# A change to a kernel

A Trainium2 kernel in Tile for eight cores. Each change is traced through the code before it is run; then its result is given, and at the end why.

## The inputs

From the reference program:

~~~python
kernel_name = 'mk_decoder_preln_d1_seqx_r4_df42ec'
~~~

The reference program's inputs, by name, type and shape, before any split over the cores:

~~~text
x: bfloat16 [32, 128, 256]
ctx_1024: bfloat16 [32, 128, 256]
L0_attn_Wq: bfloat16 [256, 256]
L0_attn_Wk: bfloat16 [256, 256]
L0_attn_Wv: bfloat16 [256, 256]
L0_attn_Wo: bfloat16 [256, 256]
L0_xattn_Wi_w: bfloat16 [8, 768]
L0_xattn_Wi_b: bfloat16 [8]
L0_xattn_Wf_w: bfloat16 [8, 768]
L0_xattn_Wf_b: bfloat16 [8]
L0_xattn_gn_w: bfloat16 [256]
L0_xattn_gn_b: bfloat16 [256]
L0_ffn_router_w: bfloat16 [256, 16]
L0_ffn_router_b: bfloat16 [16]
L0_ffn_w1: bfloat16 [16, 256, 512]
L0_ffn_b1: bfloat16 [16, 512]
L0_ffn_w2: bfloat16 [16, 512, 256]
L0_ffn_b2: bfloat16 [16, 256]
~~~

## The kernel

This version passes the check below.

~~~python
import contextlib
import math
import concourse.bass as bass
import concourse.tile as tile
from concourse import mybir
BF = mybir.dt.bfloat16
F32 = mybir.dt.float32
ACT = mybir.ActivationFunctionType
OP = mybir.AluOpType
AX = mybir.AxisListType
NB = 4
D = 256
H = 8
HD = 32
E = 16
INNER = 512
TAU = HD ** 0.5
NEG = -1.0e30
CAP = 256
NS = 1024
NT = NS // 128
YW = 2 * CAP + NS
def input_shard_spec():
    ax = ("core_a", "core_b", "hbm")
    return {"x": (ax, None, None), "ctx_1024": (ax, None, None)}
def kernel(tc, ins, outs):
    nc = tc.nc
    x, ctx = ins["x"], ins["ctx_1024"]
    out = outs[0]
    with (
        tc.sbuf_pool(name="const", bufs=1) as cp,
        tc.sbuf_pool(name="wts", bufs=1) as wp,
        tc.sbuf_pool(name="keep", bufs=1) as kp,
                tc.psum_pool(name="pf", bufs=5) as pf,
        tc.psum_pool(name="pn", bufs=2) as pn,
        tc.psum_pool(name="pa", bufs=1) as pa,
    ):
        front = contextlib.ExitStack()
        fp = front.enter_context(tc.sbuf_pool(name="front", bufs=1))
        fs = front.enter_context(tc.sbuf_pool(name="fwork", bufs=2))
        def ptile(shape, dt, name):
            return pf.tile(shape, dt, tag="f", name=name)
        x_sb = fp.tile([128, NB, D], BF, name="x_sb")
        ctx_sb = fp.tile([128, NB, D], BF, name="ctx_sb")
        wrow = fp.tile([128, 4, 2, D], BF, name="wrow")
        nc.sync.dma_start(out=x_sb[:, 0:2, :], in_=x[0:2].rearrange("b s d -> s b d"))
        names = ["L0_attn_Wq", "L0_attn_Wk", "L0_attn_Wv", "L0_attn_Wo"]
        nc.scalar.dma_start(out=x_sb[:, 2:4, :], in_=x[2:4].rearrange("b s d -> s b d"))
        for i in range(2):
            nc.sync.dma_start(out=wrow[:, i], in_=ins[names[i]][:].rearrange("(g p) d -> p g d", p=128))
        nc.scalar.preload_act_table_set("natural_log_exp_and_others")
        nc.scalar.dma_start(out=ctx_sb[:], in_=ctx[:].rearrange("b s d -> s b d"))
        for i in range(2, 4):
            nc.sync.dma_start(out=wrow[:, i], in_=ins[names[i]][:].rearrange("(g p) d -> p g d", p=128))
        grow = fp.tile([8, 2, 768], BF, name="grow")
        nc.sync.dma_start(out=grow[:, 0, :], in_=ins["L0_xattn_Wi_w"][:, :])
        nc.sync.dma_start(out=grow[:, 1, :], in_=ins["L0_xattn_Wf_w"][:, :])
        brow8 = cp.tile([2, 8], BF, name="brow8")
        nc.sync.dma_start(out=brow8[0:1], in_=ins["L0_xattn_Wi_b"][:].rearrange("(o h) -> o h", o=1))
        nc.sync.dma_start(out=brow8[1:2], in_=ins["L0_xattn_Wf_b"][:].rearrange("(o h) -> o h", o=1))
        gnw = fp.tile([128, D], BF, name="gnw")
        gnb = fp.tile([128, D], BF, name="gnb")
        nc.sync.dma_start(out=gnb[:], in_=ins["L0_xattn_gn_b"][:].partition_broadcast(128))
        nc.sync.dma_start(out=gnw[:], in_=ins["L0_xattn_gn_w"][:].partition_broadcast(128))
        rb = cp.tile([128, E], BF, name="rb")
        nc.sync.dma_start(out=rb[:], in_=ins["L0_ffn_router_b"][:].partition_broadcast(128))
        rw = cp.tile([128, 2, E], BF, name="rw")
        nc.sync.dma_start(out=rw[:], in_=ins["L0_ffn_router_w"][:].rearrange("(k p) e -> p k e", p=128))
        b1row = cp.tile([128, 128], BF, name="b1row")
        nc.gpsimd.memset(b1row[64:128], 0.0)
        nc.sync.dma_start(out=b1row[0:64], in_=ins["L0_ffn_b1"][:].rearrange("e (m p) -> (e m) p", p=128))
        b2sb = cp.tile([16, D], BF, name="b2sb")
        nc.sync.dma_start(out=b2sb[:], in_=ins["L0_ffn_b2"][:, :])
        w1 = wp.tile([128, E, 2, INNER], BF, name="w1")
        w2 = wp.tile([128, E, 4, D], BF, name="w2")
        for e in range(0, E, 2):
            nc.sync.dma_start(out=w1[:, e:e + 2], in_=ins["L0_ffn_w1"][e:e + 2].rearrange("e (k p) i -> p e k i", p=128))
            nc.sync.dma_start(out=w2[:, e:e + 2], in_=ins["L0_ffn_w2"][e:e + 2].rearrange("e (k p) i -> p e k i", p=128))
        ident = cp.tile([128, 128], BF, name="ident")
        nc.gpsimd.memset(ident[:], 0.0)
        nc.gpsimd.affine_select(out=ident[:], in_=ident[:], compare_op=OP.not_equal, fill=1.0, base=0, pattern=[[-1, 128]], channel_multiplier=1)
        bmask = fp.tile([128, 2, 8, 16], BF, name="bmask")
        nc.gpsimd.memset(bmask[:], 0.0)
        nc.gpsimd.affine_select(out=bmask[:], in_=bmask[:], compare_op=OP.is_ge, fill=NEG, base=0, pattern=[[0, 2], [-16, 8], [0, 16]], channel_multiplier=1)
        nc.gpsimd.affine_select(out=bmask[:], in_=bmask[:], compare_op=OP.is_ge, fill=NEG, base=15, pattern=[[0, 2], [16, 8], [0, 16]], channel_multiplier=-1)
        epsT = cp.tile([128, 1], F32, name="epsT")
        nc.vector.memset(epsT[:], 1e-5)
        ctxM = fp.tile([128, 2, 4, NB, 128], BF, name="ctxM")
        gpad = fp.tile([128, 2, NB, 6, 128], BF, name="gpad")
        nc.gpsimd.memset(gpad[:], 0.0)
        nc.vector.memset(ctxM[:], 0.0)
        ones = fp.tile([128, 128], F32, name="ones")
        nc.vector.memset(ones[:], 1.0)
        identf = fp.tile([128, 128], F32, name="identf")
        nc.gpsimd.tensor_copy(identf[:], ident[:])
        cmask = fp.tile([128, 128], BF, name="cmask")
        nc.gpsimd.memset(cmask[:], 0.0)
        nc.gpsimd.affine_select(out=cmask[:], in_=cmask[:], compare_op=OP.is_ge, fill=NEG, base=0, pattern=[[1, 128]], channel_multiplier=-1)
        iden3 = fp.tile([128, NB, 4, 8], BF, name="iden3")
        nc.gpsimd.memset(iden3[:], 0.0)
        nc.gpsimd.affine_select(out=iden3[:], in_=iden3[:], compare_op=OP.not_equal, fill=1.0, base=0, pattern=[[-32, NB], [-8, 4], [-1, 8]], channel_multiplier=1)
        sel1 = cp.tile([128, NB, 8], BF, name="sel1")
        nc.gpsimd.tensor_tensor(out=sel1[:], in0=iden3[:, :, 0, :], in1=iden3[:, :, 1, :], op=OP.add)
        nc.gpsimd.tensor_tensor(out=sel1[:], in0=sel1[:], in1=iden3[:, :, 2, :], op=OP.add)
        seln = cp.tile([128, NB, 8], BF, name="seln")
        nc.gpsimd.tensor_scalar(seln[:], sel1[:], -1.0, None, op0=OP.mult)
        pmc = cp.tile([128, 4], F32, name="pmc")
        nc.vector.tensor_reduce(out=pmc[:], in_=iden3[:].rearrange("p b c h -> p c b h"), axis=AX.XY, op=OP.add)
        pm = cp.tile([128, 2], F32, name="pm")
        nc.vector.tensor_scalar(pm[:, 0:1], pmc[:, 0:1], -1.0, None, op0=OP.add)
        nc.vector.tensor_scalar(pm[:, 1:2], pmc[:, 2:3], -1.0, None, op0=OP.mult)
        brow = cp.tile([2, NB * 4, 8], BF, name="brow")
        nc.gpsimd.tensor_copy(brow[:], brow8[:].unsqueeze(1).to_broadcast([2, NB * 4, 8]))
        i1 = fp.tile([128, CAP], F32, name="i1")
        nc.gpsimd.iota(i1[:], pattern=[[1, CAP]], base=1, channel_multiplier=0, allow_small_or_imprecise_dtypes=True)
        iota1 = cp.tile([128, CAP], BF, name="iota1")
        nc.gpsimd.tensor_copy(iota1[:], i1[:])
        iotaS = cp.tile([32, NS], F32, name="iotaS")
        nc.gpsimd.iota(iotaS[:], pattern=[[1, NS]], base=0, channel_multiplier=0, allow_small_or_imprecise_dtypes=True)
        slot1 = cp.tile([128, NT], F32, name="slot1")
        nc.gpsimd.iota(slot1[:], pattern=[[128, NT]], base=1, channel_multiplier=1, allow_small_or_imprecise_dtypes=True)
        onesB = cp.tile([128, 128], BF, name="onesB")
        nc.gpsimd.memset(onesB[:], 1.0)
        triS = cp.tile([128, 128], BF, name="triS")
        nc.gpsimd.memset(triS[:], 1.0)
        nc.gpsimd.affine_select(out=triS[:], in_=triS[:], compare_op=OP.is_gt, fill=0.0, base=0, pattern=[[1, 128]], channel_multiplier=-1)
        rmask = cp.tile([128, NB, E], F32, name="rmask")
        nc.gpsimd.memset(rmask[:], 1.0)
        nc.gpsimd.memset(rmask[:, :, 0:1], 0.0)
        lgx = kp.tile([128, NB, E + 4], F32, name="lgx")
        nc.gpsimd.memset(lgx[:, :, E:E + 4], -3.0e38)
        mkx = kp.tile([128, NB, E + 1], BF, name="mkx")
        wx = kp.tile([128, NB, E + 1], BF, name="wx")
        gx = kp.tile([128, NB, E + 1], BF, name="gx")
        for t in (mkx, wx, gx):
            nc.gpsimd.memset(t[:, :, 0:1], 0.0)
        tg = kp.tile([128, NB, 3, 32], BF, name="tg")
        nc.gpsimd.memset(tg[:], 0.0)
        WT = fp.tile([128, 4, 2, D], BF, name="WT")
        def wtrans(i, eng):
            pt = ptile([128, 2, 2, 128], BF, "pt")
            for kd in range(2):
                for g in range(2):
                    nc.tensor.transpose(pt[:, kd, g], wrow[:, i, g, kd * 128:(kd + 1) * 128], ident[:])
            eng(WT[:, i].rearrange("p k d -> p (k d)"), pt[:].rearrange("p k g o -> p (k g o)"))
        def rstd(var, n, bias=None, scale=1.0, tag="ln"):
            ln = fs.tile([128, n], F32, tag=tag + "l", name="ln", bufs=4)
            nc.scalar.activation(ln[:], var, ACT.Ln, bias=(bias if bias is not None else 0.0), scale=scale)
            rs = fs.tile([128, n], F32, tag=tag + "r", name="rs", bufs=4)
            nc.scalar.activation(rs[:], ln[:], ACT.Exp, scale=-0.5)
            return rs
        def stats(src, mv):
            st = fs.tile([128, 6], F32, tag="st", name="st", bufs=4)
            nc.vector.bn_stats(out=st[:], in_=src)
            nc.vector.bn_aggr(out=mv, in_=st[:])
        def transpose2(src, dst, eng):
            pt = ptile([128, 2, 128], BF, "pt")
            for k in range(2):
                nc.tensor.transpose(pt[:, k], src[:, k * 128:(k + 1) * 128], ident[:])
            eng(dst, pt[:])
        vcopy = nc.vector.tensor_copy
        acopy = nc.scalar.copy
        hnT = fp.tile([128, 2, NB, 128], BF, name="hnT")
        obf = kp.tile([128, NB, D], BF, name="obf")
        x1 = fp.tile([128, NB, D], F32, name="x1")
        x1g = fp.tile([128, NB, D], F32, name="x1g")
        xn = fp.tile([128, NB, D], BF, name="xn")
        qn = fp.tile([128, NB, D], BF, name="qn")
        xnT = [fp.tile([128, 2, 128], BF, name=f"xnT{b}") for b in range(NB)]
        qnT = [fp.tile([128, 2, 128], BF, name=f"qnT{b}") for b in range(NB)]
        mv1 = kp.tile([128, NB, 2], F32, name="mv1")
        mv2 = kp.tile([128, NB, 2], F32, name="mv2")
        BS = range(NB)
        vaug = fp.tile([128, NB, H, HD + 2], BF, name="vaug")
        ctxT = fp.tile([128, 2, NB, 128], BF, name="ctxT")
        gbias = cp.tile([128, 2], F32, name="gbias")
        def ctx_t(b):
            transpose2(ctx_sb[:, b], ctxT[:, :, b, :], vcopy if b % 2 else acopy)
        def ctx_m():
            for q in range(4):
                (nc.vector if q < 2 else nc.gpsimd).tensor_copy(ctxM[32 * q:32 * q + 32, :, q], ctxT[32 * q:32 * q + 32])
        def ctx_v():
            nc.gpsimd.memset(vaug[:, :, :, HD:HD + 2], 1.0)
            vm = fs.tile([128, NB * H], F32, name="vm")
            nc.vector.tensor_reduce(out=vm[:], in_=ctx_sb[:].rearrange("p b (h d) -> p (b h) d", d=HD), axis=AX.X, op=OP.add)
            vms = fs.tile([128, NB * H], F32, name="vms")
            nc.vector.tensor_scalar(vms[:], vm[:], 1.0 / HD, None, op0=OP.mult)
            nc.gpsimd.tensor_tensor(
                out=vaug[:, :, :, 0:HD].rearrange("p b h d -> p (b h) d"),
                in0=ctx_sb[:].rearrange("p b (h d) -> p (b h) d", d=HD),
                in1=vms[:].unsqueeze(2).to_broadcast([128, NB * H, HD]), op=OP.subtract)
        def gate_w():
            for g in range(2):
                pt = ptile([128, 6, 8], BF, "pt")
                for c6 in range(6):
                    nc.tensor.transpose(pt[:, c6], grow[:, g, c6 * 128:(c6 + 1) * 128], ident[0:8, 0:8])
                gts8 = fs.tile([128, 6, 8], BF, tag="gts8", name="gts8")
                acopy(gts8[:], pt[:])
                for b in BS:
                    (vcopy if b % 2 else acopy)(gpad[:, g, b, :, 32 * b:32 * b + 32].rearrange("p c (r h) -> p c r h", h=8), gts8[:].unsqueeze(2).to_broadcast([128, 6, 4, 8]))
            pt = ptile([128, 128], BF, "pt")
            nc.tensor.transpose(pt[:, 64:66], brow[:].rearrange("o a h -> o (a h)"), ident[0:2, 0:2])
            acopy(gbias[:], pt[:, 64:66])
        for p in range(2):
            for b in (2 * p, 2 * p + 1):
                stats(x_sb[:, b, :], mv1[:, b])
            rs = rstd(mv1[:, 2 * p:2 * p + 2, 1], 2, bias=epsT[:], tag="ln1")
            for b in (2 * p, 2 * p + 1):
                nc.vector.tensor_scalar(xn[:, b], x_sb[:, b, :], mv1[:, b, 0:1], rs[:, b % 2:b % 2 + 1], op0=OP.subtract, op1=OP.mult)
        wtrans(0, vcopy)
        wtrans(1, acopy)
        for b in BS:
            transpose2(xn[:, b], xnT[b][:], acopy)
        qks, P, rsum, vts, ots = {}, {}, {}, {}, {}
        for b in BS:
            qk = ptile([128, 2, D], F32, "qk")
            for k in range(2):
                nc.tensor.matmul(qk[:], lhsT=xnT[b][:, k], rhs=WT[:, 0:2, k, :], start=(k == 0), stop=(k == 1))
            qks[b] = fs.tile([128, 2, D], BF, tag="qks", name="qks", bufs=4)
            (acopy if b % 2 == 0 else vcopy)(qks[b][:], qk[:])
        wtrans(2, vcopy)
        for b in BS:
            ctx_t(b)
        for b in BS:
            z = ptile([128, 2, 128], F32, "z")
            nc.tensor.matmul(z[:], lhsT=ident[:], rhs=bmask[:].rearrange("p g a c -> p g (a c)"), start=True, stop=False)
            for g in range(2):
                nc.tensor.matmul(z[:, g], lhsT=qks[b][:, 1, g * 128:(g + 1) * 128], rhs=qks[b][:, 0, g * 128:(g + 1) * 128], start=False, stop=(g == 1))
            nm = fs.tile([128, 2], F32, tag="nm", name="nm", bufs=4)
            nc.vector.tensor_reduce(out=nm[:], in_=z[:], axis=AX.X, op=OP.max)
            nms = fs.tile([128, 2], F32, tag="nms", name="nms", bufs=4)
            nc.vector.tensor_scalar(nms[:], nm[:], -0.25, None, op0=OP.mult)
            P[b] = fs.tile([128, 2, 128], BF, tag="P", name="P", bufs=4)
            ssum = fs.tile([128, 2], F32, tag="ssum", name="ssum", bufs=4)
            for g in range(2):
                nc.scalar.activation(P[b][:, g], z[:, g], ACT.Exp, bias=nms[:, g:g + 1], scale=0.25, accum_out=ssum[:, g:g + 1])
            rsum[b] = fs.tile([128, 2], F32, tag="rsum", name="rsum", bufs=4)
            nc.vector.reciprocal(rsum[b][:], ssum[:])
        for b in BS:
            vt = ptile([128, 2, 128], F32, "vt")
            for g in range(2):
                for k in range(2):
                    nc.tensor.matmul(vt[:, g], lhsT=WT[:, 2, k, g * 128:(g + 1) * 128], rhs=xnT[b][:, k], start=(k == 0), stop=(k == 1))
            vts[b] = fs.tile([128, 2, 128], BF, tag="vts", name="vts", bufs=4)
            nc.vector.tensor_tensor(out=vts[b][:], in0=vt[:], in1=rsum[b][:].unsqueeze(2).to_broadcast([128, 2, 128]), op=OP.mult)
        wtrans(3, acopy)
        gate_w()
        ctx_v()
        ctx_m()
        for b in BS:
            ot = ptile([128, 2, 128], F32, "ot")
            for g in range(2):
                nc.tensor.matmul(ot[:, g], lhsT=P[b][:, g], rhs=vts[b][:, g], start=True, stop=True)
            ots[b] = fs.tile([128, 2, 128], BF, tag="ots", name="ots", bufs=4)
            acopy(ots[b][:], ot[:])
        for b in BS:
            yy = ptile([128, D], F32, "yy")
            for g in range(2):
                nc.tensor.matmul(yy[:], lhsT=ots[b][:, g], rhs=WT[:, 3, g, :], start=(g == 0), stop=(g == 1))
            nc.vector.tensor_tensor(out=x1[:, b], in0=yy[:], in1=x_sb[:, b, :], op=OP.add)
            stats(x1[:, b], mv2[:, b])
        gi = pn.tile([128, 2, 256], F32, tag="n", name="gi")
        for g in range(2):
            for b in BS:
                for c6 in range(2, 6):
                    nc.tensor.matmul(gi[:, g, 0:128], lhsT=gpad[:, g, b, c6, :], rhs=ctxT[:, c6 % 2, b, :], start=(g == 0 and b == 0 and c6 == 2), stop=False)
        for p in range(2):
            rs = rstd(mv2[:, 2 * p:2 * p + 2, 1], 2, bias=epsT[:], tag="ln2")
            for bb in (2 * p, 2 * p + 1):
                nc.vector.tensor_scalar(qn[:, bb], x1[:, bb], mv2[:, bb, 0:1], rs[:, bb % 2:bb % 2 + 1], op0=OP.subtract, op1=OP.mult)
        for b in BS:
            nc.gpsimd.tensor_tensor(out=x1g[:, b], in0=x1[:, b], in1=gnb[:], op=OP.add)
            transpose2(qn[:, b], qnT[b][:], vcopy if b % 2 else acopy)
        for g in (1, 0):
            for b in BS:
                for c6 in range(2):
                    nc.tensor.matmul(gi[:, g, 0:128], lhsT=gpad[:, g, b, c6, :], rhs=qnT[b][:, c6], start=False, stop=(g == 0 and b == NB - 1 and c6 == 1))
        gif, gii = gi[:, 1, 0:128], gi[:, 0, 0:128]
        R = 128
        fa = fs.tile([R, 128], F32, tag="fa", name="fa", bufs=1)
        nc.scalar.activation(fa[:], gif, ACT.Abs, bias=gbias[:, 1:2])
        nc.scalar.activation(fa[:], fa[:], ACT.Exp, scale=-1.0)
        nc.scalar.activation(fa[:], fa[:], ACT.Ln, bias=1.0)
        fm = fs.tile([R, 128], F32, tag="fm", name="fm", bufs=1)
        nc.vector.tensor_scalar(fm[:], gif, gbias[:, 1:2], 0.0, op0=OP.add, op1=OP.min)
        ls = fs.tile([R, 128], F32, tag="ls", name="ls", bufs=1)
        nc.vector.tensor_tensor(out=ls[:], in0=fm[:], in1=fa[:], op=OP.subtract)
        cs = fs.tile([R, 128], F32, tag="cs", name="cs", bufs=1)
        nc.vector.tensor_tensor_scan(out=cs[:], data0=ones[:], data1=ls[:], initial=0.0, op0=OP.mult, op1=OP.add)
        ng = fs.tile([R, 128], F32, tag="ng", name="ng", bufs=1)
        nc.vector.scalar_tensor_tensor(out=ng[:], in0=cs[:], scalar=gbias[:, 0:1], in1=gii, op0=OP.subtract, op1=OP.subtract)
        nmx = fs.tile([R, 128], F32, tag="nmx", name="nmx", bufs=1)
        nc.vector.tensor_tensor_scan(out=nmx[:], data0=ones[:], data1=ng[:], initial=3.0e38, op0=OP.mult, op1=OP.min)
        def split(src, nme, eng):
            hi = fs.tile([R, 128], BF, tag=nme + "hi", name="hi", bufs=1)
            eng.tensor_copy(hi[:], src[:])
            t = fs.tile([R, 128], F32, tag=nme + "t", name="t", bufs=1)
            nc.vector.scalar_tensor_tensor(out=t[:], in0=hi[:], scalar=pm[:, 0:1], in1=src[:], op0=OP.mult, op1=OP.add)
            u = fs.tile([R, 128], BF, tag=nme + "u", name="u", bufs=1)
            eng.tensor_copy(u[:], t[:])
            s = fs.tile([R, 128], BF, tag=nme + "s", name="s", bufs=1)
            nc.vector.scalar_tensor_tensor(out=s[:], in0=u[:], scalar=pm[:, 1:2], in1=t[:], op0=OP.mult, op1=OP.add)
            return s
        gs = split(ng, "g", nc.gpsimd)
        ms = split(nmx, "m", nc.vector)
        dd = fs.tile([R, 128], F32, tag="dd", name="dd", bufs=1)
        nc.gpsimd.tensor_tensor(out=dd[:], in0=nmx[:], in1=cs[:], op=OP.subtract)
        dtp = ptile([128, R], F32, "dtp")
        nc.tensor.transpose(dtp[:], dd[:], identf[:])
        emT = fs.tile([128, NB, 8], F32, tag="em", name="em", bufs=1)
        nc.scalar.activation(emT[:], dtp[:].rearrange("p (b c h) -> p b c h", b=NB, c=4)[:, :, 0, :], ACT.Exp)
        nc.gpsimd.tensor_scalar(emT[:], emT[:], TAU, None, op0=OP.mult)
        x2 = kp.tile([128, NB, D], F32, name="x2")
        hn = kp.tile([128, NB, D], BF, name="hn")
        mv3 = kp.tile([128, NB, 2], F32, name="mv3")
        numS = fp.tile([128, NB, H, HD + 2], F32, name="numS")
        def xa_ep():
            work = [(b, hh) for b in BS for hh in range(2)]
            eps, sts, cts, num = {}, {}, {}, {}
            def ep_mm(b, hh):
                ep = ptile([128, 4, 128], F32, "ep")
                nc.tensor.matmul(ep[:], lhsT=ident[:], rhs=cmask[:].unsqueeze(1).to_broadcast([128, 4, 128]), start=True, stop=False)
                nc.tensor.matmul(ep[:], lhsT=gs[:], rhs=seln[:, b, hh * 4:hh * 4 + 4].unsqueeze(2).to_broadcast([128, 4, 128]), start=False, stop=False)
                for q in range(4):
                    nc.tensor.matmul(ep[:, q], lhsT=sel1[:, b, hh * 4 + q:hh * 4 + q + 1].to_broadcast([128, 128]), rhs=ms[:], start=False, stop=(q == 3))
                dm = fs.tile([128, 4, 128], BF, tag="dm", name="dm", bufs=4)
                nc.scalar.activation(dm[:], ep[:], ACT.Exp)
                eps[(b, hh)] = dm
            def st_mm(b, hh):
                st = ptile([128, 4, 128], F32, "stp")
                for q in range(4):
                    nc.tensor.matmul(st[:, q], lhsT=ctxM[:, hh, q, b, :], rhs=qnT[b][:, hh], start=True, stop=True)
                ct = fs.tile([128, 4, 128], BF, tag="ct", name="ct", bufs=4)
                nc.vector.tensor_tensor(out=ct[:], in0=st[:], in1=eps.pop((b, hh))[:], op=OP.mult)
                cts[(b, hh)] = ct
            def num_mm(b, hh):
                if hh == 0:
                    numt = pn.tile([128, 2, 256], F32, tag="n", name="num")
                    num[b] = numt[:].rearrange("p a b -> p (a b)")[:, 0:H * (HD + 2)].rearrange("p (h d) -> p h d", h=H)
                ct = cts.pop((b, hh))
                for q in range(4):
                    nc.tensor.matmul(num[b][:, hh * 4 + q], lhsT=ct[:, q], rhs=vaug[:, b, hh * 4 + q, :], start=True, stop=True)
                if hh == 1:
                    acopy(numS[:, b], num.pop(b))
            for i in range(len(work) + 3):
                if i < len(work):
                    ep_mm(*work[i])
                if 1 <= i <= len(work):
                    st_mm(*work[i - 1])
                if i >= 3:
                    num_mm(*work[i - 3])
        def norm():
            st = {}
            for p in range(2):
                bs = slice(2 * p, 2 * p + 2)
                num = numS[:, bs, :, 0:HD]
                dn = numS[:, bs, :, HD]
                sq = fs.tile([128, 2, H, HD], F32, tag="sq", name="sq")
                nc.scalar.activation(sq[:], num, ACT.Square)
                den = fs.tile([128, 2, H], F32, tag="den", name="den")
                nc.vector.scalar_tensor_tensor(out=den[:], in0=dn, scalar=-1.0, in1=emT[:, bs], op0=OP.mult, op1=OP.max)
                nc.vector.tensor_tensor(out=den[:], in0=dn, in1=den[:], op=OP.max)
                nc.vector.tensor_scalar(den[:], den[:], TAU * 1e-6, (HD * 1e-5) ** 0.5, op0=OP.add, op1=OP.mult)
                n2 = fs.tile([128, 2, H], F32, tag="n2", name="n2")
                nc.vector.tensor_tensor(out=n2[:], in0=den[:], in1=den[:], op=OP.mult)
                var = fs.tile([128, 2, H], F32, tag="var", name="var")
                nc.vector.tensor_reduce(out=var[:], in_=sq[:], axis=AX.X, op=OP.add)
                v2 = fs.tile([128, 2 * H], F32, tag="v2", name="v2")
                nc.vector.tensor_tensor(out=v2[:], in0=var[:].rearrange("p a h -> p (a h)"), in1=n2[:].rearrange("p a h -> p (a h)"), op=OP.add)
                st[p] = rstd(v2[:], 2 * H, scale=1.0 / HD, tag="gn")
            t2s = {}
            for p in range(2):
                bs = slice(2 * p, 2 * p + 2)
                num = numS[:, bs, :, 0:HD]
                t1 = fs.tile([128, 2, D], BF, tag="t1", name="t1")
                nc.vector.tensor_tensor(out=t1[:].rearrange("p a (h d) -> p a h d", h=H), in0=num, in1=st[p][:].rearrange("p (a h) -> p a h", a=2).unsqueeze(3).to_broadcast([128, 2, H, HD]), op=OP.mult)
                t2 = fs.tile([128, 2, D], BF, tag="t2", name="t2")
                nc.vector.tensor_tensor(out=t2[:], in0=t1[:], in1=gnw[:].unsqueeze(1).to_broadcast([128, 2, D]), op=OP.mult)
                t2s[p] = t2
                nc.gpsimd.tensor_tensor(out=x2[:, 2 * p], in0=t2[:, 0], in1=x1g[:, 2 * p], op=OP.add)
                nc.vector.tensor_tensor(out=x2[:, 2 * p + 1], in0=t2[:, 1], in1=x1g[:, 2 * p + 1], op=OP.add)
            for p in range(2):
                bs = slice(2 * p, 2 * p + 2)
                for b in (2 * p + 1, 2 * p):
                    stats(x2[:, b], mv3[:, b])
                st[p] = rstd(mv3[:, bs, 1], 2, bias=epsT[:], tag="ln3")
            for b in BS:
                nc.vector.tensor_scalar(hn[:, b], x2[:, b], mv3[:, b, 0:1], st[b // 2][:, b % 2:b % 2 + 1], op0=OP.subtract, op1=OP.mult)
                transpose2(hn[:, b], hnT[:, :, b, :], acopy)
        def router():
            rl = ptile([128, NB, E], F32, "rl")
            for b in BS:
                for k in range(2):
                    nc.tensor.matmul(rl[:, b], lhsT=hnT[:, k, b, :], rhs=rw[:, k], start=(k == 0), stop=(k == 1))
            lg = lgx[:, :, 0:E]
            nc.vector.tensor_tensor(out=lg, in0=rl[:], in1=rb[:].unsqueeze(1).to_broadcast([128, NB, E]), op=OP.add)
            t8 = fs.tile([128, NB, 8], F32, tag="t8", name="t8")
            for b in BS:
                nc.vector.max(out=t8[:, b], in_=lgx[:, b, 0:E])
            ee = fs.tile([128, NB, E], F32, tag="ee", name="ee")
            nc.vector.tensor_tensor(out=ee[:], in0=lg, in1=t8[:, :, 0:1].to_broadcast([128, NB, E]), op=OP.subtract)
            nc.scalar.activation(ee[:], ee[:], ACT.Exp)
            nc.vector.memset(t8[:, :, 4:8], -3.0e38)
            lr = fs.tile([128, NB, E + 4], F32, tag="lr", name="lr")
            for b in BS:
                nc.vector.match_replace(out=lr[:, b], in_to_replace=t8[:, b], in_values=lgx[:, b], imm_value=3.0e38)
            mk = mkx[:, :, 1:E + 1]
            nc.vector.tensor_tensor(out=mk, in0=lg, in1=lr[:, :, 0:E], op=OP.not_equal)
            rk = ptile([128, NB, E], F32, "rk")
            for h in range(2):
                a, b = 2 * h, 2 * h + 1
                nc.tensor.matmul(rk[:, a], lhsT=triS[:], rhs=mkx[:, a, 1:E + 1], start=(h == 0), stop=False)
                nc.tensor.matmul(rk[:, b], lhsT=triS[:], rhs=mkx[:, b, 1:E + 1], start=False, stop=False)
                nc.tensor.matmul(rk[:, b], lhsT=onesB[:], rhs=mkx[:, a, 1:E + 1], start=False, stop=(h == 1))
            nc.vector.scalar_tensor_tensor(out=wx[:, :, 1:E + 1], in0=rk[:], scalar=1.0, in1=mk, op0=OP.add, op1=OP.mult)
            cinc = fs.tile([128, NB, E], F32, tag="cinc", name="cinc")
            nc.vector.tensor_tensor_scan(out=cinc[:].rearrange("p b e -> p (b e)"), data0=rmask[:].rearrange("p b e -> p (b e)"), data1=mkf(mk), initial=0.0, op0=OP.mult, op1=OP.add)
            cex = fs.tile([128, NB, 2, E], BF, tag="cex", name="cex")
            nc.vector.tensor_tensor(out=cex[:], in0=cinc[:].unsqueeze(2).to_broadcast([128, NB, 2, E]), in1=mk.unsqueeze(2).to_broadcast([128, NB, 2, E]), op=OP.subtract)
            rp = ptile([128, 2, 2, E], F32, "rp")
            for h in range(2):
                for t in range(2):
                    b = 2 * h + t
                    nc.tensor.matmul(rp[0:1, h, 0], lhsT=onesB[:, 0:1], rhs=mkx[:, b, 1:E + 1], start=(h == 0 and t == 0), stop=False)
                    nc.tensor.matmul(rp[0:1, h, 1], lhsT=onesB[:, 0:1], rhs=cex[:, b, 0], start=False, stop=(h == 1 and t == 1))
            nc.vector.tensor_scalar(cnt[:, 0], rp[0:1, :, 0], 1.0, None, op0=OP.max)
            nc.vector.tensor_scalar(cnt[:, 1], rp[0:1, :, 1], float(CAP), None, op0=OP.add)
            op_ = ptile([32, 4], F32, "op")
            for h in range(2):
                for t in range(2):
                    b = 2 * h + t
                    nc.tensor.matmul(op_[:, h:h + 1], lhsT=cex[:, b].rearrange("p r e -> p (r e)"), rhs=onesB[:, 0:1], start=(h == 0 and t == 0), stop=False)
                    nc.tensor.matmul(op_[0:16, 2 + h:3 + h], lhsT=mkx[:, b, 0:E], rhs=onesB[:, 0:1], start=False, stop=(h == 1 and t == 1))
            nc.vector.tensor_copy(offc[:], op_[:, 0:2])
            nc.vector.tensor_copy(cnc[:], op_[0:16, 2:4])
            nc.vector.tensor_tensor(out=tg[:, :, 0, 0:E], in0=wx[:, :, 1:E + 1], in1=wx[:, :, 0:E], op=OP.subtract)
            cc = fs.tile([128, NB, E], F32, tag="cc", name="cc")
            nc.vector.tensor_tensor(out=cc[:], in0=mk, in1=ee[:], op=OP.mult)
            cs4 = fs.tile([128, NB], F32, tag="cs4", name="cs4")
            nc.vector.tensor_reduce(out=cs4[:], in_=cc[:], axis=AX.X, op=OP.add)
            rc = fs.tile([128, NB], F32, tag="rc", name="rc")
            nc.vector.reciprocal(rc[:], cs4[:])
            nc.vector.tensor_tensor(out=gx[:, :, 1:E + 1], in0=cc[:], in1=rc[:].unsqueeze(2).to_broadcast([128, NB, E]), op=OP.mult)
            gd = fs.tile([128, NB, E], F32, tag="gd", name="gd")
            nc.gpsimd.tensor_tensor(out=gd[:], in0=gx[:, :, 1:E + 1], in1=gx[:, :, 0:E], op=OP.subtract)
            nc.gpsimd.tensor_copy(tg[:, :, 1, 0:E], gd[:])
            nc.gpsimd.tensor_tensor(out=tg[:, :, 1, E:2 * E], in0=gd[:], in1=tg[:, :, 1, 0:E], op=OP.subtract)
            nc.gpsimd.tensor_copy(tg[:, :, 2, 0:E], gx[:, :, 1:E + 1])
        def mkf(mk):
            m = fs.tile([128, NB, E], F32, tag="mkf", name="mkf")
            nc.gpsimd.tensor_copy(m[:], mk)
            return m[:].rearrange("p b e -> p (b e)")
        cnt = kp.tile([1, 2, 2, E], mybir.dt.int32, name="cnt")
        offc = kp.tile([32, 2], F32, name="offc")
        cnc = kp.tile([16, 2], BF, name="cnc")
        xa_ep()
        norm()
        router()
        front.close()
        back = contextlib.ExitStack()
        mp = back.enter_context(tc.sbuf_pool(name="moe", bufs=1))
        sp = back.enter_context(tc.sbuf_pool(name="mwork", bufs=2))
        PE_, ACT_ = mybir.EngineType.PE, mybir.EngineType.Activation
        Lm = {}
        LT = [mp.tile([128, NT, CAP], BF, name=f"LT{h}") for h in range(2)]
        S1 = [mp.tile([32, NS], BF, name=f"S1{h}") for h in range(2)]
        wgt = [mp.tile([32, 3, CAP], BF, name=f"wgt{h}") for h in range(2)]
        locs = [mp.tile([128, NT], F32, name=f"locs{h}") for h in range(2)]
        ysT = [mp.tile([128, 2, YW], BF, name=f"ysT{h}") for h in range(2)]
        every = [mp.tile([128, 8, 2 * D], BF, name=f"every{h}") for h in range(2)]
        accp = {}
        def build_L(h, g):
            Lm[(h, g)] = sp.tile([128, 2, 4, CAP], BF, tag="Lm", name="Lm", bufs=6)
            for t in range(2):
                nc.vector.tensor_tensor(
                    out=Lm[(h, g)][:, t], in0=iota1[:].unsqueeze(1).to_broadcast([128, 4, CAP]),
                    in1=wx[:, 2 * h + t, 1 + 4 * g:5 + 4 * g].unsqueeze(2).to_broadcast([128, 4, CAP]), op=OP.is_equal)
        def prep_T(h):
            tp = ptile([32, 3, 2, 128], BF, "tp")
            for t in range(2):
                for k in range(3):
                    nc.tensor.transpose(tp[:, k, t], tg[:, 2 * h + t, k], ident[:])
            vcopy(wgt[h][:].rearrange("p k c -> p (k c)"), tp[:].rearrange("p k t c -> p (k t c)"))
            nc.vector.tensor_scalar(S1[h][:], iotaS[:], offc[:, h:h + 1], None, op0=OP.is_ge)
            lp = ptile([128, NT], F32, "lp")
            for s in range(NT):
                nc.tensor.matmul(lp[:, s:s + 1], lhsT=S1[h][0:16, s * 128:(s + 1) * 128], rhs=cnc[:, h:h + 1], start=(s == 0), stop=(s == NT - 1))
            nc.vector.scalar_tensor_tensor(out=locs[h][:], in0=lp[:], scalar=-1.0, in1=slot1[:], op0=OP.mult, op1=OP.add)
            accp[h] = pa.tile([128, 2, D], F32, tag="a", name="accp")
            for t in range(2):
                nc.tensor.matmul(accp[h][:, t], lhsT=wgt[h][0:16, 2, t * 128:(t + 1) * 128], rhs=b2sb[:], start=(t == 0), stop=False)
        def build_LT(h, s2):
            V = ptile([128, 2, CAP], F32, "V")
            G = ptile([128, 2, CAP], F32, "G")
            for i in range(2):
                s = 2 * s2 + i
                nc.tensor.matmul(V[:, i], lhsT=S1[h][0:16, s * 128:(s + 1) * 128], rhs=wgt[h][0:16, 0], start=(i == 0), stop=(i == 1))
            for i in range(2):
                s = 2 * s2 + i
                nc.tensor.matmul(G[:, i], lhsT=S1[h][:, s * 128:(s + 1) * 128], rhs=wgt[h][:, 1], start=(i == 0), stop=(i == 1))
            Gs = sp.tile([128, 2, CAP], BF, tag="Gs", name="Gs")
            vcopy(Gs[:], G[:])
            for i in range(2):
                s = 2 * s2 + i
                nc.vector.scalar_tensor_tensor(out=LT[h][:, s], in0=V[:, i], scalar=locs[h][:, s:s + 1], in1=Gs[:, i], op0=OP.is_equal, op1=OP.mult)
        one = {e: nc.engines[e].to_reg(1) for e in (PE_, ACT_)}
        c2, ccap, cyw = (nc.scalar.to_reg(v) for v in (2, CAP, YW))
        regs = {}
        def load_regs(h):
            _, n_pe = nc.values_load_multi_w_load_instructions(cnt[0:1, 0, h, :], engines=[PE_], min_val=1, max_val=CAP, skip_runtime_bounds_check_because="counts of a half's 256 tokens, clamped to at least 1")
            _, n_act = nc.values_load_multi_w_load_instructions(cnt[0:1, 0, h, :], engines=[ACT_], min_val=1, max_val=CAP, skip_runtime_bounds_check_because="counts of a half's 256 tokens, clamped to at least 1")
            _, o_act = nc.values_load_multi_w_load_instructions(cnt[0:1, 1, h, :], engines=[ACT_], min_val=CAP, max_val=CAP + NS, skip_runtime_bounds_check_because="prefix sums of the counts")
            regs[h] = (n_pe, n_act, o_act)
        psh = [nc.tensor.shape_register(i) for i in range(8)]
        ash = [nc.scalar.shape_register(i) for i in range(12)]
        st_hm = {}
        def stage_a(h, e):
            n_pe, n_act, o_act = regs[h]
            o = one[PE_]
            q = 2 * (e % 4)
            nc.tensor.move_shape([psh[q], psh[q + 1]], [[(o, n_pe[e]), (o, o), (o, o), (o, o)], [(0, n_pe[e]), (o, o), (o, o), (o, o)]])
            sm, sb = psh[q], psh[q + 1]
            xg = ptile([128, 2, CAP], F32, "xg")
            first = True
            for dc in range(2):
                for t in range(2):
                    b = 2 * h + t
                    nc.tensor.matmul(xg[:, dc].shape_from_register(sm), lhsT=hn[:, b, dc * 128:(dc + 1) * 128], rhs=Lm[(h, e // 4)][:, t, e % 4].shape_from_register(sm), start=(t == 0), stop=(t == 1))
            o = one[ACT_]
            q = 3 * (e % 4)
            A, Bi, Bo = ash[q:q + 3]
            nc.scalar.move_shape([A, Bi, Bo], [
                [(o, n_act[e]), (ccap, c2), (o, o), (o, o)],
                [(o, n_act[e]), (0, c2), (ccap, c2), (o, o)],
                [(o, n_act[e]), (o_act[e], c2), (cyw, c2), (o, o)]])
            xgs = sp.tile([128, 2, CAP], BF, tag="xgs", name="xgs", bufs=3)
            fl = lambda t: t[:].rearrange("p a c -> p (a c)")
            nc.scalar.activation(fl(xgs).shape_from_register(A), fl(xg).shape_from_register(A), ACT.Copy)
            return dict(h=h, e=e, xgs=xgs, A=A, Bi=Bi, Bo=Bo, sm=sm, sb=sb)
        def stage_b(w):
            h, e, sm = w["h"], w["e"], w["sm"]
            hm = sp.tile([128, 4, CAP], BF, tag="hm", name="hm", bufs=3)
            for m2 in range(2):
                hp = pn.tile([128, 2, CAP], F32, tag="n", name="hp")
                for mi in range(2):
                    m = 2 * m2 + mi
                    em_ = 4 * e + m
                    nc.tensor.matmul(hp[:, mi].shape_from_register(sm), lhsT=b1row[:], rhs=ident[:, em_:em_ + 1].to_broadcast([128, CAP]).shape_from_register(w["sb"]), start=True, stop=False)
                    for k in range(2):
                        nc.tensor.matmul(hp[:, mi].shape_from_register(sm), lhsT=w1[:, e, k, m * 128:(m + 1) * 128], rhs=w["xgs"][:, k].shape_from_register(sm), start=False, stop=(k == 1))
                nc.scalar.activation(hm[:, 2 * m2:2 * m2 + 2].rearrange("p a c -> p (a c)").shape_from_register(w["A"]), hp[:].rearrange("p a c -> p (a c)").shape_from_register(w["A"]), ACT.Gelu)
            w["hm"] = hm
        def stage_c(w):
            h, e, sm, hm = w["h"], w["e"], w["sm"], w["hm"]
            yT = ptile([128, 2, CAP], F32, "yT")
            for dc in range(2):
                for m in range(4):
                    nc.tensor.matmul(yT[:, dc].shape_from_register(sm), lhsT=w2[:, e, m, dc * 128:(dc + 1) * 128], rhs=hm[:, m].shape_from_register(sm), start=(m == 0), stop=(m == 3))
            nc.scalar.activation(ysT[h][:].rearrange("p a c -> p (a c)").shape_from_register(w["Bo"]), yT[:].rearrange("p a c -> p (a c)").unsqueeze(1).to_broadcast([128, YW // CAP, 2 * CAP]).shape_from_register(w["Bi"]), ACT.Copy)
        def comb(h, s):
            tr = ptile([128, 2, 128], BF, "tr")
            for dc in range(2):
                nc.tensor.transpose(tr[:, dc], ysT[h][:, dc, CAP + s * 128:CAP + (s + 1) * 128], ident[:])
            yg = sp.tile([128, D], BF, tag="yg", name="yg", bufs=3)
            vcopy(yg[:], tr[:].rearrange("p a c -> p (a c)"))
            for t in range(2):
                nc.tensor.matmul(accp[h][:, t], lhsT=LT[h][:, s, t * 128:(t + 1) * 128], rhs=yg[:], start=False, stop=(s == NT - 1 and t == 1))
        def fin(h):
            nc.vector.tensor_tensor(out=obf[:, 2 * h:2 * h + 2], in0=accp[h][:], in1=x2[:, 2 * h:2 * h + 2], op=OP.add)
            send(h)
        def send(h):
            mine = obf[:, 2 * h:2 * h + 2].rearrange("p b d -> p (b d)")
            with tc.collective(replica_groups=[list(range(8))], shared_outs=[every[h][:]], sems=1) as cc:
                (recv,) = cc.sems
                cc.remote_dma_broadcast_einops(every[h][:], mine, remote_sem=recv, repeat="R p f -> S p R f")
                cc.wait_inc(recv, 16, acquire=[every[h][:]])
            for t in range(2):
                nc.sync.dma_start(out=out[:].rearrange("(r b) s d -> s r b d", r=8)[:, :, 2 * h + t], in_=every[h][:, :, t * D:(t + 1) * D])
        for h in range(2):
            for g in range(4):
                build_L(h, g)
            prep_T(h)
            load_regs(h)
        with tc.manual_schedule(engines={PE_, ACT_}):
            jobs = []
            seq = [(h, e) for h in range(2) for e in range(E)]
            ws = {}
            for i in range(len(seq) + 2):
                if i < len(seq):
                    ws[i] = stage_a(*seq[i])
                if 0 <= i - 1 < len(seq):
                    stage_b(ws[i - 1])
                if 0 <= i - 2 < len(seq):
                    stage_c(ws.pop(i - 2))
                    h, e = seq[i - 2]
                    if e < 4:
                        build_LT(h, e)
                    if h == 1 and e < NT:
                        comb(0, e)
            for s in range(NT):
                comb(1, s)
        fin(0)
        fin(1)
        back.close()
~~~

## The check

Each version is built for the chip and then run in the instruction-level simulator with its race detector on. The run must end, and the outputs must be finite and agree with the reference within bounds. A version can fail by a data race, a semaphore race, a deadlock, NaN or inf, wrong values, a read of memory that it has not written, or a refusal by the build. The simulator fills memory that was never written with NaN and refuses most reads of bytes that still belong to an earlier tile. Tile gives a tile its slot at its first write; tiles of one tag take their slots in the order in which the code first writes them, while other ready work may be reordered; a deadlock over slots is found when the kernel is built.

## Change 1, to the kernel above

~~~diff
--- before.py
+++ after.py
@@ -412,7 +412,8 @@
                 nc.tensor.matmul(rk[:, a], lhsT=triS[:], rhs=mkx[:, a, 1:E + 1], start=(h == 0), stop=False)
                 nc.tensor.matmul(rk[:, b], lhsT=triS[:], rhs=mkx[:, b, 1:E + 1], start=False, stop=False)
                 nc.tensor.matmul(rk[:, b], lhsT=onesB[:], rhs=mkx[:, a, 1:E + 1], start=False, stop=(h == 1))
-            nc.vector.scalar_tensor_tensor(out=wx[:, :, 1:E + 1], in0=rk[:], scalar=1.0, in1=mk, op0=OP.add, op1=OP.mult)
+            nc.vector.scalar_tensor_tensor(out=wf[:], in0=rk[:], scalar=1.0, in1=mk, op0=OP.add, op1=OP.mult)
+            nc.gpsimd.tensor_copy(wx[:, :, 1:E + 1], wf[:])
             cinc = fs.tile([128, NB, E], F32, tag="cinc", name="cinc")
             nc.vector.tensor_tensor_scan(out=cinc[:].rearrange("p b e -> p (b e)"), data0=rmask[:].rearrange("p b e -> p (b e)"), data1=mkf(mk), initial=0.0, op0=OP.mult, op1=OP.add)
             cex = fs.tile([128, NB, 2, E], BF, tag="cex", name="cex")
@@ -451,6 +452,7 @@
             nc.gpsimd.tensor_copy(m[:], mk)
             return m[:].rearrange("p b e -> p (b e)")
         cnt = kp.tile([1, 2, 2, E], mybir.dt.int32, name="cnt")
+        wf = kp.tile([128, NB, E], F32, name="wf")
         offc = kp.tile([32, 2], F32, name="offc")
         cnc = kp.tile([16, 2], BF, name="cnc")
         xa_ep()
@@ -469,12 +471,12 @@
         ysT = [mp.tile([128, 2, YW], BF, name=f"ysT{h}") for h in range(2)]
         every = [mp.tile([128, 8, 2 * D], BF, name=f"every{h}") for h in range(2)]
         accp = {}
-        def build_L(h, g):
-            Lm[(h, g)] = sp.tile([128, 2, 4, CAP], BF, tag="Lm", name="Lm", bufs=6)
+        def build_L(h, e):
+            eng = nc.vector if h == 0 else nc.gpsimd
+            L = sp.tile([128, 2, CAP], BF, tag=f"L{h}", name="L", bufs=6 if h == 0 else E)
             for t in range(2):
-                nc.vector.tensor_tensor(
-                    out=Lm[(h, g)][:, t], in0=iota1[:].unsqueeze(1).to_broadcast([128, 4, CAP]),
-                    in1=wx[:, 2 * h + t, 1 + 4 * g:5 + 4 * g].unsqueeze(2).to_broadcast([128, 4, CAP]), op=OP.is_equal)
+                eng.tensor_scalar(L[:, t], iota1[:], wf[:, 2 * h + t, e:e + 1], None, op0=OP.is_equal)
+            Lm[(h, e)] = L
         def prep_T(h):
             tp = ptile([32, 3, 2, 128], BF, "tp")
             for t in range(2):
@@ -486,6 +488,7 @@
             for s in range(NT):
                 nc.tensor.matmul(lp[:, s:s + 1], lhsT=S1[h][0:16, s * 128:(s + 1) * 128], rhs=cnc[:, h:h + 1], start=(s == 0), stop=(s == NT - 1))
             nc.vector.scalar_tensor_tensor(out=locs[h][:], in0=lp[:], scalar=-1.0, in1=slot1[:], op0=OP.mult, op1=OP.add)
+        def acc_start(h):
             accp[h] = pa.tile([128, 2, D], F32, tag="a", name="accp")
             for t in range(2):
                 nc.tensor.matmul(accp[h][:, t], lhsT=wgt[h][0:16, 2, t * 128:(t + 1) * 128], rhs=b2sb[:], start=(t == 0), stop=False)
@@ -499,7 +502,8 @@
                 s = 2 * s2 + i
                 nc.tensor.matmul(G[:, i], lhsT=S1[h][:, s * 128:(s + 1) * 128], rhs=wgt[h][:, 1], start=(i == 0), stop=(i == 1))
             Gs = sp.tile([128, 2, CAP], BF, tag="Gs", name="Gs")
-            vcopy(Gs[:], G[:])
+            acopy(Gs[:], G[:])
+            yield
             for i in range(2):
                 s = 2 * s2 + i
                 nc.vector.scalar_tensor_tensor(out=LT[h][:, s], in0=V[:, i], scalar=locs[h][:, s:s + 1], in1=Gs[:, i], op0=OP.is_equal, op1=OP.mult)
@@ -525,7 +529,7 @@
             for dc in range(2):
                 for t in range(2):
                     b = 2 * h + t
-                    nc.tensor.matmul(xg[:, dc].shape_from_register(sm), lhsT=hn[:, b, dc * 128:(dc + 1) * 128], rhs=Lm[(h, e // 4)][:, t, e % 4].shape_from_register(sm), start=(t == 0), stop=(t == 1))
+                    nc.tensor.matmul(xg[:, dc].shape_from_register(sm), lhsT=hn[:, b, dc * 128:(dc + 1) * 128], rhs=Lm[(h, e)][:, t].shape_from_register(sm), start=(t == 0), stop=(t == 1))
             o = one[ACT_]
             q = 3 * (e % 4)
             A, Bi, Bo = ash[q:q + 3]
@@ -561,13 +565,13 @@
             tr = ptile([128, 2, 128], BF, "tr")
             for dc in range(2):
                 nc.tensor.transpose(tr[:, dc], ysT[h][:, dc, CAP + s * 128:CAP + (s + 1) * 128], ident[:])
-            yg = sp.tile([128, D], BF, tag="yg", name="yg", bufs=3)
-            vcopy(yg[:], tr[:].rearrange("p a c -> p (a c)"))
+            yg = sp.tile([128, D], BF, tag="yg", name="yg", bufs=4)
+            (acopy if h == 1 and s % 2 else vcopy)(yg[:], tr[:].rearrange("p a c -> p (a c)"))
+            yield
             for t in range(2):
                 nc.tensor.matmul(accp[h][:, t], lhsT=LT[h][:, s, t * 128:(t + 1) * 128], rhs=yg[:], start=False, stop=(s == NT - 1 and t == 1))
         def fin(h):
             nc.vector.tensor_tensor(out=obf[:, 2 * h:2 * h + 2], in0=accp[h][:], in1=x2[:, 2 * h:2 * h + 2], op=OP.add)
-            send(h)
         def send(h):
             mine = obf[:, 2 * h:2 * h + 2].rearrange("p b d -> p (b d)")
             with tc.collective(replica_groups=[list(range(8))], shared_outs=[every[h][:]], sems=1) as cc:
@@ -576,29 +580,54 @@
                 cc.wait_inc(recv, 16, acquire=[every[h][:]])
             for t in range(2):
                 nc.sync.dma_start(out=out[:].rearrange("(r b) s d -> s r b d", r=8)[:, :, 2 * h + t], in_=every[h][:, :, t * D:(t + 1) * D])
-        for h in range(2):
-            for g in range(4):
-                build_L(h, g)
-            prep_T(h)
-            load_regs(h)
-        with tc.manual_schedule(engines={PE_, ACT_}):
-            jobs = []
+        for e in range(E):
+            build_L(1, e)
+        with tc.manual_schedule(engines={PE_, ACT_, mybir.EngineType.DVE}):
+            for e in range(3):
+                build_L(0, e)
+            load_regs(0)
             seq = [(h, e) for h in range(2) for e in range(E)]
-            ws = {}
+            later = {i: [] for i in range(64)}
+            for s2 in range(4):
+                later[3 + 2 * s2].append(lambda s2=s2: build_LT(0, s2))
+                later[12 + 2 * s2].append(lambda s2=s2: build_LT(1, s2))
+            for s in range(NT):
+                later[18 + s].append(lambda s=s: comb(0, s))
+            ws, open_ = {}, []
             for i in range(len(seq) + 2):
+                if 3 <= i + 3 < E:
+                    build_L(0, i + 3)
+                if i == 1:
+                    prep_T(0)
+                if i == 8:
+                    load_regs(1)
+                if i == 11:
+                    prep_T(1)
+                if i == 17:
+                    acc_start(0)
+                if i == 27:
+                    fin(0)
                 if i < len(seq):
                     ws[i] = stage_a(*seq[i])
                 if 0 <= i - 1 < len(seq):
                     stage_b(ws[i - 1])
                 if 0 <= i - 2 < len(seq):
                     stage_c(ws.pop(i - 2))
-                    h, e = seq[i - 2]
-                    if e < 4:
-                        build_LT(h, e)
-                    if h == 1 and e < NT:
-                        comb(0, e)
-            for s in range(NT):
-                comb(1, s)
-        fin(0)
-        fin(1)
+                for g in open_:
+                    for _ in g:
+                        pass
+                open_ = [f() for f in later[i]]
+                for g in open_:
+                    next(g)
+            acc_start(1)
+            gs_ = []
+            for s in range(NT + 2):
+                if s < NT:
+                    gs_.append(comb(1, s))
+                    next(gs_[-1])
+                if s >= 2:
+                    next(gs_[s - 2], None)
+            fin(1)
+        send(0)
+        send(1)
         back.close()
~~~

### Trace

1. The hunks in order.
 - Router: rank product goes to `wf` (F32), then a gpsimd copy fills `wx[:, :, 1:E + 1]`.
 - `wf` is a new `kp` tile, [128, 4, 16] F32, 256 bytes per partition.
 - `build_L(h, e)`: one expert per tile, tags `L0` (6 bufs, DVE) and `L1` (16 bufs, gpsimd), `tensor_scalar` with a pointer scalar.
 - `acc_start` is split out of `prep_T`; it touches pool `pa`, tag `a`.
 - `build_LT` copies `Gs` on ACT and becomes a generator.
 - `stage_a` indexes `Lm[(h, e)][:, t]`.
 - `comb`: `yg` bufs 4, copy on ACT for odd `s` of half 1, generator.
 - `fin` no longer sends. The driver puts DVE into the manual order and reschedules everything; `send` is called at the end.

2. Is `wf` written before use, under that name? It is created before `router()` is called, so the closure resolves. The DVE instruction writes all 4 x 16 columns. Its readers are the gpsimd copy and `build_L`, both later in the code. `wx` column 0 keeps its memset of 0, columns 1 to 16 come from the copy, and the `tg` subtraction reads `wx` after it. Ranks are integers up to 256, exact in bf16, so the two forms agree. Tile inserts the cross-engine waits on `wf` and `wx`.

3. Are the new operands legal? `iota1` is BF in SBUF, `wf[:, 2 * h + t, e:e + 1]` is [128, 1] F32, and the output is BF in SBUF. The Trainium skill's VectorE page allows a [P, 1] operand read per partition. Gpsimd touches no PSUM here: `wx`, `wf`, `iota1` and `L` are all SBUF. Whether the gpsimd form takes `is_equal` with a pointer scalar is not settled by a skill page, but the operand form itself breaks no printed rule. `acopy(Gs[:], G[:])` and the ACT copy of `tr` read PSUM, which ScalarE may do. Numerically, `L` is 1 where iota equals rank; an unselected token has rank 0 and iota starts at 1, so it matches nothing.

4. Space. Old `Lm` was 6 x 4 KiB = 24 KiB. The new tags take 6 x 1 + 16 x 1 = 22 KiB, and `yg` grows by 512 bytes. The moe side shrinks. `kp` grows by 256 bytes. PSUM stays at 5 + 2 + 1 = 8 banks.

5. Does `L` arrive in time? Before the loop, experts 0, 1, 2 are built. Trip 0 builds 3, trip 12 builds 15, trip 13 fails `i + 3 < E`. So trip `i` uses an `L` built three trips earlier. Expert 6, at trip 3, is the seventh tile of tag `L0` and needs expert 0's slot; its readers were emitted in `stage_a` of trip 0. Expert 15 needs expert 9's slot, read in trip 9. Half 1 has 16 slots for 16 tiles, so gpsimd never waits for PE to free a slot of tag `L1`.

6. Could generators run out of order or be left open? At trip 3 `build_LT(0, 0)` runs to its `yield`; trip 4 exhausts it after `stage_c`. Half 0 opens at 3, 5, 7, 9; half 1 at 12, 14, 16, 18; `comb(0, s)` at 18 to 25. The last `comb` closes in trip 26, and the loop ends at trip 33, so none stays open. `prep_T(0)` at 1 precedes 3, and `prep_T(1)` at 11 precedes 12. In the tail, `s` from 0 to 9 starts 0..7 and finishes 0..7 two trips later.

7. Can the five slots of tag `f` lock up with PE, ACT and DVE all in order? Ordinary trip 4: V, G held, then `xg` and `yT`, four tiles. Worst is trip 18: V, G, `tr`; then trip 19: `xg`, `yT`, five tiles. The next is `tr` for `s = 1`; V's DVE readers are emitted just before, by the loop closing `open_`. For `xg` of 19, `xg` of 18 is already copied by ACT. Trip 1 adds `tp` and `lp`, whose DVE readers are emitted inside `prep_T`. In the tail each `tr` is copied before the yield. Every needed release precedes its request in emission order, so no cycle arises.

8. The smaller pools. `yg`: in the tail three are live (s, s-1, s-2) against 4 slots; in the loop one is held across a trip. `Gs`: one held, 2 slots. `xgs` and `hm` keep their use across adjacent stages with 3 slots. `hp` remains two on tag `n`.

9. Accumulator and bits. `acc_start(0)` at trip 17: `start` only for t = 0. The PSUM page of the Trainium skill says this clears the bank's bits, so t = 1 overwrites its disjoint columns, and later `start=False` writes add. `comb(0, 0)` adds in trip 19, `comb(0, 7)` in trip 26, `fin(0)` reads in trip 27. `acc_start(1)` follows the loop and takes the single slot after that read. No other group uses that bank. Each `V` and `G` opens with one `start` and fills disjoint columns too.

10. Is `ysT[0]` complete before `comb(0, 0)`? `stage_c` of expert 15 runs in trip 17; the transposes are in trip 18. Expert 31 runs in trip 33, before the tail. `LT[0]` is finished in trip 10, `LT[1]` in trip 19. The 256 x 4 selections fill exactly 1024 slots, so no NaN column is read.

11. Registers and ordering of the loads. `load_regs(0)` precedes trip 0; `load_regs(1)` at trip 8 precedes `stage_a` of trip 16. Both read `cnt`, written in `router`. The same number of values is loaded per engine as before. Shape registers still cycle by 4 while a job spans 3 trips.

12. `obf` and the sends. `fin(0)` and `fin(1)` write disjoint halves; both sends follow in code, each with its own `every[h]` and its own `wait_inc`. Moving `send(0)` later removes no wait, since each collective carries its own.

13. Weighing: nothing found fails. The riskiest access is V, held over a trip and read by DVE after an ACT copy; it closes with `for _ in g:` emitted before the next `open_` is filled. Remaining doubt is the gpsimd `is_equal` with a pointer scalar and register loads inside the manual block. The forecast is a pass.

Verdict before the run: it passes the check (chance of passing: 82 in 100).

### Result

The version passed the check.

## Why change 1 passed

A near version deadlocked:

~~~text
concourse.bass_interp.DeadlockException: Deadlock detected!
Tile accp_1744 (needed by I-1745, InstMatmult from kernel.py::493) is waiting for a slot of tag 'a' of pool 'pa' (bufs=1); all of that tag's slots are held by accp_1203.
If the tiles on a line above must be live at the same time, raise bufs= for their tag or give some of them another tag.
Core 0, ins I-1746, InstMatmult from kernel.py::493 deadlocked waiting for instruction I-1745, InstMatmult from kernel.py::493 to start in instruction I-1746
Core 0, ins I-1747, InstMoveShape from kernel.py::524 deadlocked waiting for instruction I-1746, InstMatmult from kernel.py::493 to start in instruction I-1747
[cut]
~~~

From that version to this one:

~~~diff
--- before.py
+++ after.py
@@ -489,4 +489,5 @@
                 nc.tensor.matmul(lp[:, s:s + 1], lhsT=S1[h][0:16, s * 128:(s + 1) * 128], rhs=cnc[:, h:h + 1], start=(s == 0), stop=(s == NT - 1))
             nc.vector.scalar_tensor_tensor(out=locs[h][:], in0=lp[:], scalar=-1.0, in1=slot1[:], op0=OP.mult, op1=OP.add)
+        def acc_start(h):
             accp[h] = pa.tile([128, 2, D], F32, tag="a", name="accp")
             for t in range(2):
@@ -572,5 +573,4 @@
         def fin(h):
             nc.vector.tensor_tensor(out=obf[:, 2 * h:2 * h + 2], in0=accp[h][:], in1=x2[:, 2 * h:2 * h + 2], op=OP.add)
-            send(h)
         def send(h):
             mine = obf[:, 2 * h:2 * h + 2].rearrange("p b d -> p (b d)")
@@ -604,4 +604,8 @@
                 if i == 11:
                     prep_T(1)
+                if i == 17:
+                    acc_start(0)
+                if i == 27:
+                    fin(0)
                 if i < len(seq):
                     ws[i] = stage_a(*seq[i])
@@ -616,4 +620,5 @@
                 for g in open_:
                     next(g)
+            acc_start(1)
             gs_ = []
             for s in range(NT + 2):
@@ -623,5 +628,6 @@
                 if s >= 2:
                     next(gs_[s - 2], None)
-        fin(0)
-        fin(1)
+            fin(1)
+        send(0)
+        send(1)
         back.close()
~~~

The place most easily broken is the single slot of tag `a` in pool `pa` (`bufs=1`), which both halves' `accp` tiles need. By the check's statement, a tile takes its slot at its first write, here the first bias matmul on `b2sb`. Half 0's slot comes free only after its last access, the `accp[0]` read in `fin(0)`.

In this version the order is closed. `acc_start(0)` is emitted at trip 17, `comb(0, s)` finishes in trip 26, `fin(0)` stands at trip 27 inside the manual block, and `acc_start(1)` follows the loop. Each holder's last reader is therefore emitted before the next holder's first write.

In the near version those matmuls were the tail of `prep_T`, so `prep_T(1)` at `i == 11` asked for the slot. Half 0's combines start only at trip 18, and `fin(0)` came after the block. PE runs in written order there, so it stopped at I-1745, and the half-0 work that would free the slot was queued behind it. The message says this: `accp_1744` waits for tag `a`, "held by accp_1203", and I-1746 and then the move-shape I-1747 wait in a chain behind I-1745.

On a chip. No chip run of this version is shown, and a pass in the simulator leaves that open.

The trace in hindsight. The forecast was right. Step 9 decided it: `acc_start(1)` "takes the single slot after that read" of `fin(0)`.

Step 7's count holds as well. `stage_a` and `stage_c` run before `open_` is closed, so in trip 18 `xg` and `yT` precede V, G and `tr`. The next request is trip 19's `xg`, then its `yT`. So V, G and `tr` of trip 18 and `xg` and `yT` of trip 19 are five requests in a row, and V's DVE readers are emitted before the sixth, `tr` for `s = 1`, as the step says.

The pass settles step 3's doubt about the gpsimd `is_equal` for the build and simulator, and step 13's doubt about register loads inside the manual block.

To carry over. When an engine is put into manual order and a `bufs=1` tag serves two successive tiles, check that the last reader of the first tile is emitted before the first write of the second, and that no work feeding that reader is queued behind that write.
